# A change to a kernel

A Trainium2 kernel in Tile for eight cores. Each change is traced through the code before it is run; then its result is given, and at the end why.

## The inputs

From the reference program:

~~~python
kernel_name = 'mk_flamingo_gated_d1_seqx_r4_a3a7af'
~~~

The reference program's inputs, by name, type and shape, before any split over the cores:

~~~text
x: bfloat16 [16, 256, 256]
ctx_1024: bfloat16 [16, 256, 256]
g_xattn: bfloat16 [1]
g_ffn: bfloat16 [1]
L0_xattn_wq: bfloat16 [256, 256]
L0_xattn_wk: bfloat16 [256, 256]
L0_xattn_wv: bfloat16 [256, 256]
L0_ffn_Wg: bfloat16 [8, 256]
L0_ffn_W1: bfloat16 [8, 704, 256]
L0_ffn_W2: bfloat16 [8, 704, 256]
L0_ffn_W3: bfloat16 [8, 256, 704]
~~~

## The kernel

This version passes the check below.

~~~python
import concourse.bass as bass
from concourse import mybir
from concourse.dve_ops import TENSOR_MUL_SAT, TENSOR_SCALAR_MUL_SAT
from concourse.libnrt import ArmIdentity, fabric_of
F32 = mybir.dt.float32
BF = mybir.dt.bfloat16
FH = mybir.dt.float16
I32 = mybir.dt.int32
U32 = mybir.dt.uint32
AF = mybir.ActivationFunctionType
ALU = mybir.AluOpType
AX = mybir.AxisListType
ET = mybir.EngineType
GROUPS = [list(range(8))]
BIG = 3.0e38
def input_shard_spec():
    ax = ("core_a", "core_b", "hbm")
    return {
        "x": (ax, None, None),
        "ctx_1024": (ax, None, None),
        "L0_ffn_W1": (ax, None, None),
        "L0_ffn_W2": (ax, None, None),
        "L0_ffn_W3": (ax, None, None),
    }
def chip_arms():
    arms = {}
    for k in range(128):
        a = ArmIdentity(k, n=128)
        arms[a.logical] = a
    return arms
def kernel(tc, ins, outs):
    nc = tc.nc
    x_d, c_d = ins["x"], ins["ctx_1024"]
    w1_d, w2_d, w3_d = ins["L0_ffn_W1"], ins["L0_ffn_W2"], ins["L0_ffn_W3"]
    out_d = outs[0]
    V, A, G, T, SP = nc.vector, nc.scalar, nc.gpsimd, nc.tensor, nc.sync
    arms, fab = chip_arms(), fabric_of(None)
    def root_of(arm):
        t = arms[arm.logical - arm.logical % 8].pa
        return t, fab.reachable_engines(arm.pa.rid, arm.pa.se_id, t.rid, t.se_id)
    with tc.sbuf_pool(name="sb", bufs=1) as sb, tc.psum_pool(name="ps", bufs=1) as pp:
        def tl(name, shape, dt, **kw):
            return sb.tile(shape, dt, name=name, **kw)
        bank = [pp.tile([128, 512], F32, name=f"bank{i}") for i in range(8)]
        def bv(i, dt=F32):
            return bank[i][:] if dt == F32 else bank[i][:].bitcast(dt)
        cyc = [0, 1, 2, 3, 4, 5]
        def nxt():
            i = cyc.pop(0)
            cyc.append(i)
            return i
        with tc.manual_schedule(engines={ET.PE, ET.Activation, ET.DVE, ET.Pool}):
            wc = tl("wc", [128, 11, 256], BF, tag="r3")
            w3 = tl("w3", [128, 2, 704], BF, tag="r0")
            gx = tl("gx", [128, 2], BF)
            wg = tl("wg", [8, 256], BF)
            def warm(n, i=None):
                for _ in range(n):
                    T.matmul(bv(7)[:, 64:512] if i is None else bv(i), lhsT=zz[:, 0:128], rhs=zz[:, 0:448 if i is None else 512], start=True, stop=True)
            wqk = tl("wqk", [128, 3, 2, 256], BF, tag="r2")
            xb = tl("xb", [128, 2, 2, 256], BF)
            cb = tl("cb", [128, 2, 2, 256], BF)
            SP.dma_start(out=wc[:, 1:6, :], in_=w1_d[0, 0:640, :].rearrange("(p j) d -> p j d", j=5))
            A.dma_start(out=wc[0:64, 0, :], in_=w1_d[0, 640:704, :])
            SP.dma_start(out=wc[64:128, 0, :], in_=w2_d[0, 640:704, :])
            A.dma_start(out=wg[:], in_=ins["L0_ffn_Wg"][:, :])
            for i, nm in ((1, "L0_xattn_wk"), (0, "L0_xattn_wq")):
                (A, SP)[i].dma_start(out=wqk[:, i, :, :], in_=ins[nm][:, :].rearrange("(t p) h -> p t h", p=128))
            SP.dma_start(out=cb[:].rearrange("p b j d -> p b (j d)"), in_=c_d[:, :, :].rearrange("b (p j) d -> p b (j d)", j=2))
            A.dma_start(out=xb[:].rearrange("p b j d -> p b (j d)"), in_=x_d[:, :, :].rearrange("b (p j) d -> p b (j d)", j=2))
            A.dma_start(out=wc[:, 6:11, :], in_=w2_d[0, 0:640, :].rearrange("(p j) d -> p j d", j=5))
            A.dma_start(out=wqk[:, 2, :, :], in_=ins["L0_xattn_wv"][:, :].rearrange("(t p) h -> p t h", p=128))
            SP.dma_start(out=w3[:], in_=w3_d[0, :, :].rearrange("(t p) h -> p t h", p=128))
            cs, xs = [cb[:, b] for b in range(2)], [xb[:, b] for b in range(2)]
            idb = tl("idb", [128, 128], BF)
            idh = tl("idh", [128, 128], FH)
            ones = tl("ones", [128, 128], BF)
            tri = tl("tri", [128, 128], BF)
            io256 = tl("io256", [128, 256], BF)
            io512 = tl("io512", [128, 512], FH)
            io8 = tl("io8", [128, 8], F32)
            iof = tl("iof", [128, 512], F32, tag="q1")
            zz = tl("zz", [128, 512], BF)
            mh = tl("mh", [128, 4], F32)
            z8 = tl("z8", [128, 8], F32)
            ci = tl("ci", [128, 4], I32)
            wT = tl("wT", [128, 22, 128], BF)
            w3T = tl("w3T", [128, 6, 2, 128], BF)
            WT1 = tl("WT1", [128, 8, 1536], BF)
            WT2 = tl("WT2", [128, 8, 1280], BF)
            W3 = tl("W3", [128, 8, 1536], BF)
            ev = tl("ev", [128, 8, 2, 2, 256], BF)
            V.memset(zz[:], 0.0)
            V.memset(mh[:], -0.5)
            V.memset(z8[:], 0.0)
            for i, v in enumerate((1, 2, 256, 768)):
                V.memset(ci[:, i:i + 1], v)
            G.memset(ones[:], 1.0)
            G.affine_select(out=idb[:], in_=ones[:], compare_op=ALU.is_equal, fill=0.0, base=0,
                            pattern=[[1, 128]], channel_multiplier=-1)
            G.memset(w3T[64:128, 5, :, :], 0.0)
            G.dma_start(out=gx[:, 0:1], in_=ins["g_xattn"][:].unsqueeze(0).broadcast_to([128, 1]))
            G.dma_start(out=gx[:, 1:2], in_=ins["g_ffn"][:].unsqueeze(0).broadcast_to([128, 1]))
            G.tensor_copy(out=idh[:], in_=idb[:])
            G.affine_select(out=tri[:], in_=ones[:], compare_op=ALU.is_ge, fill=0.0, base=0,
                            pattern=[[1, 128]], channel_multiplier=-1)
            for i in range(6):
                T.matmul(bv(i), lhsT=zz[:, 0:128], rhs=zz[:], start=True, stop=True)
            gs = tl("gs", [8, 1], F32)
            wgc = tl("wgc", [8, 256], F32)
            wgh = tl("wgh", [8, 2, 256], BF)
            wgT = tl("wgT", [128, 2, 2, 8], BF)
            V.tensor_reduce(out=gs[:], in_=wg[:], axis=AX.X, op=ALU.add)
            V.tensor_scalar(out=gs[:], in0=gs[:], scalar1=-1.0 / 256, scalar2=None, op0=ALU.mult)
            V.tensor_scalar(out=wgc[:], in0=wg[:], scalar1=gs[:], scalar2=None, op0=ALU.add)
            V.tensor_copy(out=wgh[:, 0, :], in_=wgc[:])
            V.tensor_tensor(out=wgh[:, 1, :], in0=wgc[:], in1=wgh[:, 0, :], op=ALU.subtract)
            th = tl("th", [128, 2], F32)
            A.activation(out=th[:], in_=gx[:], func=AF.Tanh)
            wcoll = tc.collective(replica_groups=GROUPS, shared_outs=[WT1[:], WT2[:], W3[:]], sems=3, stream="w")
            wcc = wcoll.__enter__()
            def w_tr(blocks, p):
                for i, (t, j) in enumerate(blocks):
                    T.transpose(p[:, i * 128:(i + 1) * 128], wc[:, j, t * 128:(t + 1) * 128], idb[:])
            def w_out(eng, o0, n, p):
                eng(out=wT[:, o0:o0 + n, :].rearrange("p j q -> p (j q)"), in_=p[:, 0:n * 128])
            w_tr([(0, 0), (1, 0)] + [(0, j) for j in range(1, 6)], bv(0, BF))
            w_out(V.tensor_copy, 0, 7, bv(0, BF))
            w_tr([(1, j) for j in range(1, 6)], bv(1, BF))
            w_out(V.tensor_copy, 7, 5, bv(1, BF))
            winc1 = wcc.remote_dma_broadcast_einops(
                WT1[:], wT[:, 0:12, :].rearrange("p j q -> p (j q)"), remote_sem=wcc.sems[0], repeat="R p f -> S p R f")
            G.memset(ev[:].rearrange("p a b c d -> p (a b c d)").bitcast(F32), 0.0)
            wqkT = tl("wqkT", [128, 3, 2, 256], BF, tag="r1")
            cx = [tl(f"cx{b}", [128, 2, 2, 2, 128], BF) for b in range(2)]
            def tr_qkv(i, p):
                for ht in range(2):
                    for dt in range(2):
                        T.transpose(p[:, ht * 256 + dt * 128: ht * 256 + dt * 128 + 128],
                                    wqk[:, i, dt, ht * 128:(ht + 1) * 128], idb[:])
            def tr_cx(b, p):
                for w, src in enumerate((cs[b], xs[b])):
                    for dt in range(2):
                        for j in range(2):
                            o = ((w * 2 + dt) * 2 + j) * 128
                            T.transpose(p[:, o:o + 128], src[:, j, dt * 128:(dt + 1) * 128], idb[:])
            def cx_out(b, w, p):
                A.copy(out=cx[b][:, w, :, :, :].rearrange("p t j q -> p (t j q)"), in_=p[:, w * 512:w * 512 + 512])
            for i in (1, 0):
                tr_qkv(i, bv(2, BF)[:, i * 512:(i + 1) * 512])
            V.tensor_copy(out=wqkT[:, 0:2, :, :].rearrange("p i a b -> p (i a b)"), in_=bv(2, BF))
            warm(1, 6)
            for hl in range(2):
                for dt in range(2):
                    T.transpose(bv(6, BF)[:, (hl * 2 + dt) * 8:(hl * 2 + dt) * 8 + 8], wgh[:, hl, dt * 128:(dt + 1) * 128], idb[0:8, 0:8])
            V.tensor_copy(out=wgT[:].rearrange("p a b c -> p (a b c)"), in_=bv(6, BF)[:, 0:32])
            tr_cx(0, bv(3, BF))
            cx_out(0, 0, bv(3, BF))
            cx_out(0, 1, bv(3, BF))
            warm(1, 7)
            pm = [bv(m)[:, 0:256] for m in (1, 2)]
            for m in range(2):
                for k in range(2):
                    T.matmul(pm[m], lhsT=wqkT[:, 1, k, m * 128:(m + 1) * 128], rhs=wqkT[:, 0, k, :], start=k == 0, stop=k == 1)
            w_tr([(0, j) for j in range(6, 11)], bv(0, BF))
            w_tr([(1, j) for j in range(6, 11)], bv(7, BF))
            tr_cx(1, bv(4, BF))
            tr_qkv(2, bv(5, BF)[:, 0:512])
            st = tl("st", [128, 4, 6], F32)
            mv = tl("mv", [128, 4, 2], F32)
            rs = tl("rs", [128, 4], F32)
            ms = tl("ms", [128, 2], F32)
            Mh = tl("Mh", [128, 2, 2, 256], BF, tag="q0")
            def x_stat(*qs):
                for q in qs:
                    V.bn_stats(out=st[:, q, :], in_=xs[q // 2][:, q % 2, :])
            def x_agg(b):
                for q in (b * 2, b * 2 + 1):
                    V.bn_aggr(out=mv[:, q, :], in_=st[:, q, :])
            def x_rs(b):
                r = rs[:, b * 2:b * 2 + 2]
                V.tensor_scalar(out=r, in0=mv[:, b * 2:b * 2 + 2, 1], scalar1=1e-5, scalar2=None, op0=ALU.add)
                G.tensor_tensor(out=r, in0=r, in1=mh[:, 0:2], op=ALU.pow)
            x_stat(0)
            for m in range(2):
                V.tensor_reduce(out=ms[:, m:m + 1], in_=pm[m], axis=AX.X, op=ALU.add)
            V.tensor_scalar(out=ms[:], in0=ms[:], scalar1=-1.0 / 256, scalar2=None, op0=ALU.mult)
            for m in range(2):
                A.activation(out=Mh[:, 0, m, :], in_=pm[m], func=AF.Identity, bias=ms[:, m:m + 1])
            w_out(V.tensor_copy, 12, 5, bv(0, BF))
            for m in range(2):
                V.scalar_tensor_tensor(out=Mh[:, 1, m, :], in0=pm[m], scalar=ms[:, m:m + 1],
                                       in1=Mh[:, 0, m, :], op0=ALU.add, op1=ALU.subtract)
            cx_out(1, 0, bv(4, BF))
            A.copy(out=wqkT[:, 2, :, :].rearrange("p a b -> p (a b)"), in_=bv(5, BF)[:, 0:512])
            w_out(V.tensor_copy, 17, 5, bv(7, BF))
            winc2 = wcc.remote_dma_broadcast_einops(
                WT2[:], wT[:, 12:22, :].rearrange("p j q -> p (j q)"), remote_sem=wcc.sems[1], repeat="R p f -> S p R f")
            x_stat(1)
            x_agg(0)
            x_rs(0)
            x_stat(2)
            GW = [tl(f"GW{b}", [128, 2, 2, 256], BF) for b in range(2)]
            vv = [tl(f"vv{b}", [128, 2, 256], FH) for b in range(2)]
            pGv = []
            for b in range(2):
                pG = bv((0, 5)[b])
                for m in range(2):
                    n = 0
                    for hl in range(2):
                        for k in range(2):
                            T.matmul(pG[:, m * 256:(m + 1) * 256], lhsT=Mh[:, hl, k, m * 128:(m + 1) * 128],
                                     rhs=cx[b][:, 0, k, :, :].rearrange("p j q -> p (j q)"), start=n == 0, stop=n == 3)
                            n += 1
                pGv.append(pG.rearrange("p (m d) -> p m d", m=2))
                A.copy(out=GW[b][:, 0, :, :], in_=pGv[b])
                if b == 0:
                    cx_out(1, 1, bv(4, BF))
            def gw_lo(b):
                V.tensor_tensor(out=GW[b][:, 1, :, :], in0=pGv[b], in1=GW[b][:, 0, :, :], op=ALU.subtract)
            gw_lo(0)
            Pt = [tl(f"P{b}", [128, 2, 256], FH) for b in range(2)]
            nb = [tl(f"nb{b}", [128, 2], F32) for b in range(2)]
            sm = [tl(f"sm{b}", [128, 2], F32) for b in range(2)]
            wu = tl("wu", [128, 2, 16], BF)
            vw = [tl(f"vw{b}", [128, 2, 2, 8], FH) for b in range(2)]
            def logits(b):
                pl = [bv(i)[:, 0:256] for i in ((1, 2), (5, 0))[b]]
                for hl in range(2):
                    for j in range(2):
                        for k in range(2):
                            T.matmul(pl[j], lhsT=cx[b][:, 1, k, j, :], rhs=GW[b][:, hl, k, :], start=hl + k == 0, stop=hl + k == 2)
                return pl
            def s_red(b, pl, j):
                V.tensor_reduce(out=nb[b][:, j:j + 1], in_=pl[j], axis=AX.X, op=ALU.max)
            def s_exp(b, pl, j):
                V.scalar_tensor_tensor(out=nb[b][:, j:j + 1], in0=nb[b][:, j:j + 1], scalar=-1.0,
                                       in1=rs[:, b * 2 + j:b * 2 + j + 1], op0=ALU.mult, op1=ALU.mult)
                A.activation(out=Pt[b][:, j, :], in_=pl[j], func=AF.Exp, bias=nb[b][:, j:j + 1],
                             scale=rs[:, b * 2 + j:b * 2 + j + 1], accum_out=sm[b][:, j:j + 1])
            def vw_evac(b):
                ps = bv(6 + b)
                V.tensor_copy(out=vw[b][:, 0, :, :].rearrange("p j e -> p (j e)"), in_=ps[:, 0:16])
                V.tensor_tensor(out=vw[b][:, 1, :, :].rearrange("p j e -> p (j e)"), in0=ps[:, 0:16],
                                in1=vw[b][:, 0, :, :].rearrange("p j e -> p (j e)"), op=ALU.subtract)
            pu = bv(6)[:, 128:144]
            for m in range(2):
                n = 0
                for k in range(2):
                    for hl in range(2):
                        T.matmul(pu[:, m * 8:m * 8 + 8], lhsT=wqkT[:, 2, k, m * 128:(m + 1) * 128], rhs=wgT[:, hl, k, :],
                                 start=n == 0, stop=n == 3)
                        n += 1
            V.tensor_copy(out=wu[:, 0, :], in_=pu)
            V.tensor_tensor(out=wu[:, 1, :], in0=pu, in1=wu[:, 0, :], op=ALU.subtract)
            x_stat(3)
            pl0 = logits(0)
            s_red(0, pl0, 0)
            x_agg(1)
            s_exp(0, pl0, 0)
            x_rs(1)
            G.iota(iof[:], pattern=[[1, 512]], base=1, channel_multiplier=0,
                   allow_small_or_imprecise_dtypes=True)
            G.tensor_scalar(out=io8[:], in0=iof[:, 0:8], scalar1=-1.0, scalar2=None, op0=ALU.add)
            G.tensor_copy(out=io256[:], in_=iof[:, 0:256])
            G.tensor_copy(out=io512[:], in_=iof[:])
            gw_lo(1)
            s_red(0, pl0, 1)
            s_exp(0, pl0, 1)
            pv = [bv(3 + b) for b in range(2)]
            for b in range(2):
                for j in range(2):
                    for k in range(2):
                        T.matmul(pv[b][:, j * 256:(j + 1) * 256], lhsT=cx[b][:, 0, k, j, :], rhs=wqk[:, 2, k, :], start=k == 0, stop=k == 1)
            def vv_out(b):
                A.copy(out=vv[b][:].rearrange("p j d -> p (j d)"), in_=pv[b])
            vv_out(0)
            for b in range(2):
                ps = bv(6 + b)
                for j in range(2):
                    n = 0
                    for k in range(2):
                        for hl in range(2):
                            T.matmul(ps[:, j * 8:j * 8 + 8], lhsT=cx[b][:, 0, k, j, :], rhs=wu[:, hl, k * 8:k * 8 + 8], start=n == 0, stop=n == 3)
                            n += 1
            pl1 = logits(1)
            w3p, w3q = bv(2, BF), bv(1, BF)[:, 512:1024]
            def w3_tr(js):
                for j in js:
                    for dt in range(2):
                        o = (j * 2 + dt) * 128
                        if j < 4:
                            T.transpose(w3p[:, o:o + 128], w3[:, dt, 0:640].rearrange("p (q j) -> p j q", j=5)[:, j, :], idb[:])
                        elif j == 4:
                            T.transpose(w3q[:, o - 1024:o - 896], w3[:, dt, 0:640].rearrange("p (q j) -> p j q", j=5)[:, j, :], idb[:])
                        else:
                            T.transpose(w3q[0:64, o - 1024:o - 896], w3[:, dt, 640:704], idb[:])
            def w3_out(a, n):
                if a < 4:
                    A.copy(out=w3T[:, a:a + n, :, :].rearrange("p j t q -> p (j t q)"), in_=w3p[:, a * 256:(a + n) * 256])
                else:
                    A.copy(out=w3T[:, 4, :, :].rearrange("p t q -> p (t q)"), in_=w3q[:, 0:256])
                    A.copy(out=w3T[0:64, 5, :, :].rearrange("p t q -> p (t q)"), in_=w3q[0:64, 256:512])
            def w3_send():
                wi = wcc.remote_dma_broadcast_einops(
                    W3[:], w3T[:].rearrange("p j t q -> p (j t q)"), remote_sem=wcc.sems[2], repeat="R p f -> S p R f")
                wcc.wait_inc(wcc.sems[0], winc1, acquire=[WT1[:]])
                wcc.wait_inc(wcc.sems[1], winc2, acquire=[WT2[:]])
                wcc.wait_inc(wcc.sems[2], wi, acquire=[W3[:]])
                wcoll.__exit__(None, None, None)
            PT = [tl(f"PT{b}", [128, 2, 2, 128], FH) for b in range(2)]
            x1 = [tl(f"x1_{b}", [128, 2, 256], F32) for b in range(2)]
            xtb = [tl(f"xtb{b}", [128, 2, 256], BF) for b in range(2)]
            S = [tl(f"S{b}", [128, 2, 8, 256], BF) for b in range(2)]
            rank = [tl(f"rank{b}", [128, 24], F32) for b in range(2)]
            oh = [tl(f"oh{b}", [128, 2, 2, 8], BF) for b in range(2)]
            wts = [tl(f"wts{b}", [128, 2, 2], F32) for b in range(2)]
            po_ = [None, None]
            mx8 = [tl(f"mx8{b}", [128, 2, 8], F32) for b in range(2)]
            ix8 = [tl(f"ix8{b}", [128, 2, 8], U32) for b in range(2)]
            msk = [tl(f"msk{b}", [128, 2, 8], BF) for b in range(2)]
            posm = [tl(f"posm{b}", [128, 2, 8], F32) for b in range(2)]
            st2 = [tl(f"st2{b}", [128, 2, 6], F32) for b in range(2)]
            mv2 = [tl(f"mv2{b}", [128, 2, 2], F32) for b in range(2)]
            rs2 = [tl(f"rs2{b}", [128, 2], F32) for b in range(2)]
            nbm = [tl(f"nbm{b}", [128, 2], F32) for b in range(2)]
            nbi = [tl(f"nbi{b}", [128, 2, 8], I32) for b in range(2)]
            bas = [tl(f"bas{b}", [128, 8], F32) for b in range(2)]
            def st_scale(b, j):
                V.reciprocal(out=sm[b][:, j:j + 1], in_=sm[b][:, j:j + 1])
                V.tensor_scalar(out=Pt[b][:, j, :], in0=Pt[b][:, j, :], scalar1=sm[b][:, j:j + 1], scalar2=th[:, 0:1],
                                op0=ALU.mult, op1=ALU.mult)
            pPT = bv(1, FH)[:, 0:512]
            def st_tr(b, j):
                for kt in range(2):
                    T.transpose(pPT[:, j * 256 + kt * 128:j * 256 + kt * 128 + 128], Pt[b][:, j, kt * 128:(kt + 1) * 128], idh[:])
            def st_pt(b, j, eng):
                eng(out=PT[b][:, j, :, :].rearrange("p a c -> p (a c)"), in_=pPT[:, j * 256:j * 256 + 256])
            def st_pv(b):
                po = bv((3, 5)[b]).rearrange("p (j d) -> p j d", j=2)
                po_[b] = po
                ps = bv(6 + b)
                for j in range(2):
                    o = ps[:, 16 + j * 8:24 + j * 8]
                    n = 0
                    for k in range(2):
                        for hl in range(2):
                            T.matmul(o, lhsT=cx[b][:, 1, k, j, :], rhs=wgT[:, hl, k, :], start=n == 0, stop=False)
                            n += 1
                    for kt in range(2):
                        for hl in range(2):
                            n += 1
                            T.matmul(o, lhsT=PT[b][:, j, kt, :], rhs=vw[b][:, hl, kt, :], start=False, stop=n == 8)
                for j in range(2):
                    T.matmul(po[:, j, :], lhsT=idb[:], rhs=xs[b][:, j, :], start=True, stop=False)
                    for kt in range(2):
                        T.matmul(po[:, j, :], lhsT=PT[b][:, j, kt, :], rhs=vv[b][:, kt, :], start=False, stop=kt == 1)
            def st_top(b):
                ps = bv(6 + b)
                for j in range(2):
                    V.max(out=mx8[b][:, j, :], in_=ps[:, 16 + j * 8:24 + j * 8])
                for j in range(2):
                    V.max_index(out=ix8[b][:, j, :], in_max=mx8[b][:, j, :], in_values=ps[:, 16 + j * 8:24 + j * 8])
            def st_oh(b):
                V.tensor_tensor(out=oh[b][:], in0=io8[:].unsqueeze(1).unsqueeze(1).broadcast_to([128, 2, 2, 8]),
                                in1=ix8[b][:, :, 0:2].unsqueeze(3).broadcast_to([128, 2, 2, 8]), op=ALU.is_equal)
                V.tensor_tensor(out=msk[b][:], in0=oh[b][:, :, 0, :], in1=oh[b][:, :, 1, :], op=ALU.add)
            def st_rank(b):
                ps = bv(6 + b)
                T.matmul(ps[:, 32:40], lhsT=tri[:], rhs=msk[b][:, 0, :], start=True, stop=True)
                T.matmul(ps[:, 40:48], lhsT=tri[:], rhs=msk[b][:, 1, :], start=True, stop=False)
                T.matmul(ps[:, 40:48], lhsT=ones[:], rhs=msk[b][:, 0, :], start=False, stop=True)
                for j in range(2):
                    T.matmul(ps[:, 48:56], lhsT=ones[:], rhs=msk[b][:, j, :], start=j == 0, stop=j == 1)
            def st_stat(b):
                for j in range(2):
                    V.bn_stats(out=st2[b][:, j, :], in_=po_[b][:, j, :])
            def st_agg(b):
                for j in range(2):
                    V.bn_aggr(out=mv2[b][:, j, :], in_=st2[b][:, j, :])
                V.tensor_scalar(out=rs2[b][:], in0=mv2[b][:, :, 1], scalar1=1e-5, scalar2=None, op0=ALU.add)
                G.tensor_tensor(out=rs2[b][:], in0=rs2[b][:], in1=mh[:, 0:2], op=ALU.pow)
            def st_pos(b):
                ps = bv(6 + b)
                V.tensor_tensor(out=posm[b][:], in0=ps[:, 32:48].rearrange("p (j e) -> p j e", j=2), in1=msk[b][:], op=ALU.mult)
                V.tensor_scalar(out=nbi[b][:, 0, :], in0=ps[:, 48:56], scalar1=1.0, scalar2=None, op0=ALU.max)
            def st_rcopy(b):
                A.copy(out=rank[b][:], in_=bv(6 + b)[:, 32:56])
            def st_nbm(b):
                V.scalar_tensor_tensor(out=nbm[b][:], in0=mv2[b][:, :, 0], scalar=-1.0, in1=rs2[b][:], op0=ALU.mult, op1=ALU.mult)
            def st_xtb(b, js=(0, 1)):
                for j in js:
                    A.activation(out=xtb[b][:, j, :], in_=po_[b][:, j, :], func=AF.Identity, bias=nbm[b][:, j:j + 1], scale=rs2[b][:, j:j + 1])
            def st_x1(b):
                A.copy(out=x1[b][:], in_=po_[b])
            def st_bas(b):
                cnt = rank[b][:, 16:24]
                V.tensor_tensor_scan(out=bas[b][:], data0=cnt, data1=z8[:], initial=0.0, op0=ALU.add, op1=ALU.add)
                V.tensor_tensor(out=bas[b][:], in0=bas[b][:], in1=cnt, op=ALU.subtract)
                V.tensor_copy(out=nbi[b][:, 1, :], in_=bas[b][:])
                V.scalar_tensor_tensor(out=wts[b][:], in0=mx8[b][:, :, 0:2], scalar=th[:, 1:2],
                                       in1=rs2[b][:].unsqueeze(2).broadcast_to([128, 2, 2]), op0=ALU.mult, op1=ALU.mult)
            def st_S(b, eng, es):
                for e in es:
                    for j in range(2):
                        eng.tensor_scalar(out=S[b][:, j, e, :], in0=io256[:], scalar1=posm[b][:, j, e:e + 1], scalar2=None, op0=ALU.is_equal)
            why = "a group has 256 tokens and 512 pairs"
            _, cr = nc.values_load_multi_w_load_instructions(
                ci[0:1, 0:4], engines=(ET.PE, ET.Activation, ET.DVE), min_val=1, max_val=768, skip_runtime_bounds_check_because=why)
            c1, c2, c256, c768 = cr
            def load_regs(b, row, engines, lo, hi):
                r = []
                for i in range(2):
                    _, q = nc.values_load_multi_w_load_instructions(
                        nbi[b][0:1, row, i * 4:i * 4 + 4], engines=engines, min_val=lo, max_val=hi, skip_runtime_bounds_check_because=why)
                    r += list(q)
                return r
            def set_shapes(b, en):
                n = load_regs(b, 0, (en.engine,), 1, 256)
                for i in (0, 4):
                    if en is T:
                        T.move_shape([T.shape_register(b * 8 + i + q) for q in range(4)],
                                     [[(c1, n[i + q]), (c1, c1), (c1, c1), (c1, c1)] for q in range(4)])
                    else:
                        en.move_shape([en.shape_register(b * 16 + i + q) for q in range(4)],
                                      [[(c1, n[i + q]), (c256, c2), (c1, c1), (c1, c1)] for q in range(4)])
                        en.move_shape([en.shape_register(b * 16 + 8 + i + q) for q in range(4)],
                                      [[(c1, n[i + q]), (c768, c2), (c1, c1), (c1, c1)] for q in range(4)])
            hp = [tl(f"h{e}", [128, 6, 3, 256], BF, tag=f"r{e}") for e in range(4)]
            hs = [hp[e // 3][:, :, e % 3, :] for e in range(12)]
            yT = [tl(f"yT{b}", [128, 2, 768], BF) for b in range(2)]
            Sw = [tl(f"Sw{b}", [128, 2, 2, 512], BF, tag="Sw") for b in range(2)]
            swT = [tl(f"swT{b}", [128, 4, 2, 128], BF, tag=f"q{b}") for b in range(2)]
            yv = [tl(f"yv{b}", [128, 4, 256], BF) for b in range(2)]
            pos = [tl(f"pos{b}", [128, 2, 2], F32) for b in range(2)]
            tmp = tl("tmp", [128, 2, 2, 8], F32)
            xgs = {}
            def gather(g, e, bk=None, full=False):
                Rn = T.shape_register(g * 8 + e)
                p = bv(nxt() if bk is None else bk).rearrange("p (t n) -> p t n", t=2)
                for dt in range(2):
                    for j in range(2):
                        T.matmul(p[:, dt, :].shape_from_register(Rn), lhsT=xtb[g][:, j, dt * 128:(dt + 1) * 128],
                                 rhs=S[g][:, j, e, :].shape_from_register(Rn), start=j == 0, stop=j == 1)
                xg = tl("xg", [128, 2, 256], BF, tag="xg", bufs=8)
                R = A.shape_register(g * 16 + e)
                if full:
                    A.copy(out=xg[:], in_=p)
                else:
                    A.activation(out=xg[:].shape_from_register(R), in_=p.shape_from_register(R), func=AF.Copy)
                xgs[g, e] = xg
            def ffn_m(g, e, up):
                Rn = T.shape_register(g * 8 + e)
                xg = xgs[g, e]
                h = hs[(g * 8 + e) % 12]
                for pr in range(3):
                    p = bv(nxt()).rearrange("p (q n) -> p q n", q=2)
                    for q in range(2):
                        i = pr * 2 + q
                        for k in range(2):
                            if i == 5:
                                lw = WT1[:, e, k * 128 + 64 * up:k * 128 + 64 * up + 128]
                            elif up:
                                lw = WT2[:, e, (k * 5 + i) * 128:(k * 5 + i + 1) * 128]
                            else:
                                lw = WT1[:, e, (2 + k * 5 + i) * 128:(3 + k * 5 + i) * 128]
                            T.matmul(p[:, q, :].shape_from_register(Rn), lhsT=lw, rhs=xg[:, k, :].shape_from_register(Rn), start=k == 0, stop=k == 1)
                    hv = h[:, pr * 2:pr * 2 + 2, 0:256]
                    if up:
                        R2 = V.shape_register(g * 16 + 8 + e)
                        V.custom_op(TENSOR_MUL_SAT, out=hv.shape_from_register(R2), in0=p.shape_from_register(V.shape_register(g * 16 + e)),
                                    in1=hv.shape_from_register(R2), s0=BIG, s1=-BIG)
                    else:
                        A.activation(out=hv.shape_from_register(A.shape_register(g * 16 + 8 + e)),
                                     in_=p.shape_from_register(A.shape_register(g * 16 + e)), func=AF.Silu)
            def gate(g, e):
                ffn_m(g, e, 0)
            def up(g, e):
                ffn_m(g, e, 1)
            ysem = tc.alloc_semaphore("ysem")
            def ffn_b(g, es, base):
                for e in es:
                    Rn = T.shape_register(g * 8 + e)
                    Wv = W3[:, e, :].rearrange("p (j t q) -> p j t q", t=2, q=128)
                    i = nxt()
                    p = bv(i).rearrange("p (t n) -> p t n", t=2)
                    for dt in range(2):
                        for blk in range(6):
                            T.matmul(p[:, dt, :].shape_from_register(Rn), lhsT=Wv[:, blk, dt, :],
                                     rhs=hs[(g * 8 + e) % 12][:, blk, 0:256].shape_from_register(Rn), start=blk == 0, stop=blk == 5)
                    with tc.tile_critical(name="y_out", done={(ysem, 1): [bank[i], yT[g]]}):
                        V.custom_op(TENSOR_SCALAR_MUL_SAT, out=yT[g][:, :, bass.ds(base[e], 256)].shape_from_register(V.shape_register(g * 16 + 8 + e)),
                                    in0=p.shape_from_register(V.shape_register(g * 16 + e)),
                                    s0=1.0, s1=1.0, imm2=BIG).then_inc(ysem, 1)
            def sw_pos(g):
                t = rank[g][:, 0:16].rearrange("p (j e) -> p j e", j=2)
                V.tensor_tensor(out=t, in0=t, in1=bas[g][:].unsqueeze(1).broadcast_to([128, 2, 8]), op=ALU.add)
                V.tensor_tensor(out=tmp[:], in0=t.unsqueeze(2).broadcast_to([128, 2, 2, 8]), in1=oh[g][:], op=ALU.mult)
                V.tensor_reduce(out=pos[g][:], in_=tmp[:], axis=AX.X, op=ALU.add)
            def sw_build(g, j):
                for k in range(2):
                    V.tensor_scalar(out=Sw[g][:, k, j, :], in0=io512[:], scalar1=pos[g][:, j, k:k + 1], scalar2=wts[g][:, j, k:k + 1],
                                    op0=ALU.is_equal, op1=ALU.mult)
            def sw_tr(g, engs):
                for hf in range(2):
                    p = bv(nxt())
                    for s in range(2):
                        for j in range(2):
                            c = (s * 2 + j) * 128
                            for k in range(2):
                                T.matmul(p[:, c:c + 128], lhsT=Sw[g][:, k, j, (hf * 2 + s) * 128:(hf * 2 + s + 1) * 128], rhs=idb[:],
                                         start=k == 0, stop=k == 1)
                    engs[hf](out=swT[g][:, hf * 2:hf * 2 + 2, :, :].rearrange("p a b c -> p (a b c)"), in_=p)
            def y_tr(g):
                for hf in range(2):
                    p = bv(nxt(), BF)[:, 0:512]
                    for s in range(2):
                        for dt in range(2):
                            T.transpose(p[:, (s * 2 + dt) * 128:(s * 2 + dt + 1) * 128],
                                        yT[g][:, dt, (hf * 2 + s) * 128:(hf * 2 + s + 1) * 128], idb[:])
                    (A.copy if hf == 0 else V.tensor_copy)(out=yv[g][:, hf * 2:hf * 2 + 2, :].rearrange("p a b -> p (a b)"), in_=p)
            def combine(g, j):
                po = bv(nxt())[:, 0:256]
                for s in range(4):
                    T.matmul(po, lhsT=swT[g][:, s, j, :], rhs=yv[g][:, s, :], start=s == 0, stop=s == 3)
                res = tl(f"res{g}_{j}", [128, 256], BF)
                V.tensor_tensor(out=res[:], in0=po, in1=x1[g][:, j, :], op=ALU.add)
                return res
            ov = out_d[:, :, :].rearrange("(r b) (p j) d -> b j p r d", b=2, j=2)
            def send(g, pieces):
                res = [combine(g, j) for j in range(2)]
                for arm in tc.SwitchCoreId([ET.Pool], n=128):
                    r = arm.logical % 8
                    t, m = root_of(arm)
                    for j, p0, p1, sem in pieces:
                        cc.remote_dma(ev[p0:p1, r, g, j, :], res[j][p0:p1, :], remote_sem=cc.sems[sem],
                                      pid=t.pnc, routing_id=t.rid, dma_engine_mask=m)
                    if r == 0:
                        tot = sum(bin(root_of(arms[arm.logical + q])[1]).count("1") for q in range(8))
                        for j, p0, p1, sem in pieces:
                            cc.wait_inc(cc.sems[sem], tot, acquire=[ev[p0:p1, :, g, j, :]])
                for j, p0, p1, sem in pieces:
                    SP.dma_start(out=ov[g, j][p0:p1], in_=ev[p0:p1, :, g, j, :])
            st_scale(0, 0)
            vw_evac(0)
            st_scale(0, 1)
            st_tr(0, 0)
            w3_tr(range(0, 4))
            st_tr(0, 1)
            w3_tr((4, 5))
            st_pt(0, 0, A.copy)
            vv_out(1)
            w3_out(0, 1)
            s_red(1, pl1, 0)
            st_pt(0, 1, V.tensor_copy)
            s_exp(1, pl1, 0)
            s_red(1, pl1, 1)
            vw_evac(1)
            s_exp(1, pl1, 1)
            dum = tl("dum", [128, 2], F32)
            A.activation(out=dum[:], in_=th[:], func=AF.Silu)
            st_pv(0)
            st_top(0)
            st_oh(0)
            st_scale(1, 0)
            st_rank(0)
            st_tr(1, 0)
            st_stat(0)
            st_agg(0)
            warm(2)
            st_pos(0)
            st_S(0, V, (0,))
            st_S(0, G, (6,))
            st_scale(1, 1)
            st_tr(1, 1)
            set_shapes(0, T)
            w3_out(1, 1)
            set_shapes(0, A)
            st_rcopy(0)
            st_nbm(0)
            st_xtb(0)
            st_S(0, V, (1,))
            for j in range(2):
                st_pt(1, j, V.tensor_copy)
            st_x1(0)
            warm(3)
            gather(0, 0, 0)
            gather(0, 1, 4)
            w3_out(2, 2)
            w3_out(4, 2)
            w3_send()
            st_pv(1)
            st_S(0, V, (2, 3))
            st_top(1)
            st_oh(1)
            st_stat(1)
            st_agg(1)
            cyc[:] = [6, 1, 2, 0, 4, 3]
            with tc.collective(replica_groups=GROUPS, shared_outs=[ev[:]], sems=6, stream="o") as cc:
                for e in range(8):
                    gate(0, e)
                    if e < 6:
                        gather(0, e + 2)
                    if e == 0:
                        st_rank(1)
                        st_pos(1)
                        st_S(0, V, (4, 5))
                        st_nbm(1)
                        st_S(0, V, (7,))
                        st_S(1, G, range(0, 8))
                    if e == 2:
                        st_rcopy(1)
                        set_shapes(1, T)
                        st_xtb(1, (0,))
                        st_bas(0)
                        set_shapes(0, V)
                        sw_pos(0)
                    if e == 3:
                        st_xtb(1, (1,))
                    if e == 5:
                        base = load_regs(0, 1, (ET.DVE,), 0, 512)
                    if e == 6:
                        set_shapes(1, A)
                cyc.append(7)
                up(0, 0)
                gather(1, 0)
                up(0, 1)
                st_x1(1)
                cyc.append(5)
                up(0, 2)
                gate(1, 0)
                set_shapes(1, V)
                up(0, 3)
                gather(1, 1)
                up(0, 4)
                gate(1, 1)
                up(0, 5)
                gather(1, 2)
                up(0, 6)
                gate(1, 2)
                up(0, 7)
                gather(1, 3)
                up(1, 0)
                gate(1, 3)
                up(1, 1)
                up(1, 2)
                up(1, 3)
                ffn_b(0, (0, 1), base)
                st_bas(1)
                gather(1, 4)
                ffn_b(0, (2, 3), base)
                gate(1, 4)
                gather(1, 5)
                ffn_b(0, (4, 5), base)
                gate(1, 5)
                ffn_b(0, (6, 7), base)
                sw_build(0, 0)
                sw_build(0, 1)
                up(1, 4)
                gather(1, 6)
                sw_tr(0, (A.copy, A.copy))
                y_tr(0)
                up(1, 5)
                gate(1, 6)
                gather(1, 7)
                sw_pos(1)
                up(1, 6)
                send(0, ((0, 0, 128, 0), (1, 0, 128, 1)))
                gate(1, 7)
                sw_build(1, 0)
                sw_build(1, 1)
                base = load_regs(1, 1, (ET.DVE,), 0, 512)
                up(1, 7)
                ffn_b(1, (0, 1, 2, 3), base)
                sw_tr(1, (A.copy, A.copy))
                ffn_b(1, (4, 5, 6, 7), base)
                warm(3, nxt())
                y_tr(1)
                warm(2, nxt())
                send(1, ((0, 0, 64, 2), (0, 64, 128, 3), (1, 0, 64, 4), (1, 64, 128, 5)))
~~~

## The check

Each version is built for the chip and then run in the instruction-level simulator with its race detector on. The run must end, and the outputs must be finite and agree with the reference within bounds. A version can fail by a data race, a semaphore race, a deadlock, NaN or inf, wrong values, a read of memory that it has not written, or a refusal by the build. The simulator fills memory that was never written with NaN and refuses most reads of bytes that still belong to an earlier tile. Tile gives a tile its slot at its first write; tiles of one tag take their slots in the order in which the code first writes them, while other ready work may be reordered; a deadlock over slots is found when the kernel is built.

## Change 1, to the kernel above

~~~diff
--- before.py
+++ after.py
@@ -61,14 +61,14 @@
             xb = tl("xb", [128, 2, 2, 256], BF)
             cb = tl("cb", [128, 2, 2, 256], BF)
             SP.dma_start(out=wc[:, 1:6, :], in_=w1_d[0, 0:640, :].rearrange("(p j) d -> p j d", j=5))
+            A.dma_start(out=wg[:], in_=ins["L0_ffn_Wg"][:, :])
             A.dma_start(out=wc[0:64, 0, :], in_=w1_d[0, 640:704, :])
-            SP.dma_start(out=wc[64:128, 0, :], in_=w2_d[0, 640:704, :])
-            A.dma_start(out=wg[:], in_=ins["L0_ffn_Wg"][:, :])
-            for i, nm in ((1, "L0_xattn_wk"), (0, "L0_xattn_wq")):
-                (A, SP)[i].dma_start(out=wqk[:, i, :, :], in_=ins[nm][:, :].rearrange("(t p) h -> p t h", p=128))
+            A.dma_start(out=wc[64:128, 0, :], in_=w2_d[0, 640:704, :])
+            for i, nm in ((0, "L0_xattn_wq"), (1, "L0_xattn_wk")):
+                (SP, A)[i].dma_start(out=wqk[:, i, :, :], in_=ins[nm][:, :].rearrange("(t p) h -> p t h", p=128))
             SP.dma_start(out=cb[:].rearrange("p b j d -> p b (j d)"), in_=c_d[:, :, :].rearrange("b (p j) d -> p b (j d)", j=2))
             A.dma_start(out=xb[:].rearrange("p b j d -> p b (j d)"), in_=x_d[:, :, :].rearrange("b (p j) d -> p b (j d)", j=2))
-            A.dma_start(out=wc[:, 6:11, :], in_=w2_d[0, 0:640, :].rearrange("(p j) d -> p j d", j=5))
+            SP.dma_start(out=wc[:, 6:11, :], in_=w2_d[0, 0:640, :].rearrange("(p j) d -> p j d", j=5))
             A.dma_start(out=wqk[:, 2, :, :], in_=ins["L0_xattn_wv"][:, :].rearrange("(t p) h -> p t h", p=128))
             SP.dma_start(out=w3[:], in_=w3_d[0, :, :].rearrange("(t p) h -> p t h", p=128))
             cs, xs = [cb[:, b] for b in range(2)], [xb[:, b] for b in range(2)]
@@ -107,14 +107,11 @@
             for i in range(6):
                 T.matmul(bv(i), lhsT=zz[:, 0:128], rhs=zz[:], start=True, stop=True)
             gs = tl("gs", [8, 1], F32)
-            wgc = tl("wgc", [8, 256], F32)
+            wgc = tl("wgc", [8, 256], BF)
             wgh = tl("wgh", [8, 2, 256], BF)
             wgT = tl("wgT", [128, 2, 2, 8], BF)
-            V.tensor_reduce(out=gs[:], in_=wg[:], axis=AX.X, op=ALU.add)
-            V.tensor_scalar(out=gs[:], in0=gs[:], scalar1=-1.0 / 256, scalar2=None, op0=ALU.mult)
-            V.tensor_scalar(out=wgc[:], in0=wg[:], scalar1=gs[:], scalar2=None, op0=ALU.add)
-            V.tensor_copy(out=wgh[:, 0, :], in_=wgc[:])
-            V.tensor_tensor(out=wgh[:, 1, :], in0=wgc[:], in1=wgh[:, 0, :], op=ALU.subtract)
+            A.activation(out=wgc[:], in_=wg[:], func=AF.Identity, scale=-1.0 / 256, accum_out=gs[:])
+            A.activation(out=wgh[:, 0, :], in_=wg[:], func=AF.Identity, bias=gs[:])
             th = tl("th", [128, 2], F32)
             A.activation(out=th[:], in_=gx[:], func=AF.Tanh)
             wcoll = tc.collective(replica_groups=GROUPS, shared_outs=[WT1[:], WT2[:], W3[:]], sems=3, stream="w")
@@ -150,13 +147,14 @@
                 tr_qkv(i, bv(2, BF)[:, i * 512:(i + 1) * 512])
             V.tensor_copy(out=wqkT[:, 0:2, :, :].rearrange("p i a b -> p (i a b)"), in_=bv(2, BF))
             warm(1, 6)
+            tr_cx(0, bv(3, BF))
+            cx_out(0, 0, bv(3, BF))
+            cx_out(0, 1, bv(3, BF))
+            V.scalar_tensor_tensor(out=wgh[:, 1, :], in0=wg[:], scalar=gs[:], in1=wgh[:, 0, :], op0=ALU.add, op1=ALU.subtract)
             for hl in range(2):
                 for dt in range(2):
                     T.transpose(bv(6, BF)[:, (hl * 2 + dt) * 8:(hl * 2 + dt) * 8 + 8], wgh[:, hl, dt * 128:(dt + 1) * 128], idb[0:8, 0:8])
             V.tensor_copy(out=wgT[:].rearrange("p a b c -> p (a b c)"), in_=bv(6, BF)[:, 0:32])
-            tr_cx(0, bv(3, BF))
-            cx_out(0, 0, bv(3, BF))
-            cx_out(0, 1, bv(3, BF))
             warm(1, 7)
             pm = [bv(m)[:, 0:256] for m in (1, 2)]
             for m in range(2):
@@ -284,7 +282,7 @@
                             T.matmul(ps[:, j * 8:j * 8 + 8], lhsT=cx[b][:, 0, k, j, :], rhs=wu[:, hl, k * 8:k * 8 + 8], start=n == 0, stop=n == 3)
                             n += 1
             pl1 = logits(1)
-            w3p, w3q = bv(2, BF), bv(1, BF)[:, 512:1024]
+            w3p, w3q = bv(4, BF), bv(1, BF)[:, 0:512]
             def w3_tr(js):
                 for j in js:
                     for dt in range(2):
@@ -330,12 +328,12 @@
                 V.reciprocal(out=sm[b][:, j:j + 1], in_=sm[b][:, j:j + 1])
                 V.tensor_scalar(out=Pt[b][:, j, :], in0=Pt[b][:, j, :], scalar1=sm[b][:, j:j + 1], scalar2=th[:, 0:1],
                                 op0=ALU.mult, op1=ALU.mult)
-            pPT = bv(1, FH)[:, 0:512]
+            pPT = [[bv(i, FH)[:, 0:256] for i in q] for q in ((1, 2), (2, 0))]
             def st_tr(b, j):
                 for kt in range(2):
-                    T.transpose(pPT[:, j * 256 + kt * 128:j * 256 + kt * 128 + 128], Pt[b][:, j, kt * 128:(kt + 1) * 128], idh[:])
+                    T.transpose(pPT[b][j][:, kt * 128:kt * 128 + 128], Pt[b][:, j, kt * 128:(kt + 1) * 128], idh[:])
             def st_pt(b, j, eng):
-                eng(out=PT[b][:, j, :, :].rearrange("p a c -> p (a c)"), in_=pPT[:, j * 256:j * 256 + 256])
+                eng(out=PT[b][:, j, :, :].rearrange("p a c -> p (a c)"), in_=pPT[b][j])
             def st_pv(b):
                 po = bv((3, 5)[b]).rearrange("p (j d) -> p j d", j=2)
                 po_[b] = po
@@ -543,65 +541,63 @@
                     SP.dma_start(out=ov[g, j][p0:p1], in_=ev[p0:p1, :, g, j, :])
             st_scale(0, 0)
             vw_evac(0)
-            st_scale(0, 1)
             st_tr(0, 0)
-            w3_tr(range(0, 4))
-            st_tr(0, 1)
-            w3_tr((4, 5))
             st_pt(0, 0, A.copy)
             vv_out(1)
-            w3_out(0, 1)
+            st_scale(0, 1)
+            st_tr(0, 1)
             s_red(1, pl1, 0)
             st_pt(0, 1, V.tensor_copy)
             s_exp(1, pl1, 0)
             s_red(1, pl1, 1)
+            s_exp(1, pl1, 1)
             vw_evac(1)
-            s_exp(1, pl1, 1)
             dum = tl("dum", [128, 2], F32)
             A.activation(out=dum[:], in_=th[:], func=AF.Silu)
             st_pv(0)
             st_top(0)
             st_oh(0)
-            st_scale(1, 0)
+            w3_tr(range(6))
             st_rank(0)
-            st_tr(1, 0)
             st_stat(0)
             st_agg(0)
             warm(2)
             st_pos(0)
             st_S(0, V, (0,))
             st_S(0, G, (6,))
-            st_scale(1, 1)
-            st_tr(1, 1)
             set_shapes(0, T)
-            w3_out(1, 1)
+            w3_out(0, 2)
             set_shapes(0, A)
             st_rcopy(0)
             st_nbm(0)
             st_xtb(0)
+            st_scale(1, 0)
+            st_scale(1, 1)
             st_S(0, V, (1,))
+            warm(2)
             for j in range(2):
+                st_tr(1, j)
                 st_pt(1, j, V.tensor_copy)
             st_x1(0)
-            warm(3)
             gather(0, 0, 0)
-            gather(0, 1, 4)
+            gather(0, 1, 2)
             w3_out(2, 2)
             w3_out(4, 2)
             w3_send()
-            st_pv(1)
             st_S(0, V, (2, 3))
-            st_top(1)
-            st_oh(1)
-            st_stat(1)
-            st_agg(1)
-            cyc[:] = [6, 1, 2, 0, 4, 3]
+            cyc[:] = [6, 3, 1, 0, 2, 4]
             with tc.collective(replica_groups=GROUPS, shared_outs=[ev[:]], sems=6, stream="o") as cc:
                 for e in range(8):
                     gate(0, e)
                     if e < 6:
                         gather(0, e + 2)
                     if e == 0:
+                        st_pv(1)
+                        st_top(1)
+                        st_oh(1)
+                        st_stat(1)
+                        st_agg(1)
+                    if e == 1:
                         st_rank(1)
                         st_pos(1)
                         st_S(0, V, (4, 5))
~~~

### Trace

1. The diff, hunk by hunk.
- Loads: `wg`, both halves of `wc[:, 0, :]`, `wqk[:, 0/1]` and `wc[:, 6:11]` change queue or order between SP and A.
- Gate weights: `wgc` becomes BF. Five V instructions become two A activations, with the low half built later by V.
- The `wgh` transposes into bank 6 move after `cx_out(0, 1, ...)`.
- `w3p` moves from bank 2 to bank 4, and `w3q` to columns 0:512 of bank 1.
- `pPT` becomes a table: b=0 uses banks 1, 2 and b=1 uses banks 2, 0.
- The middle section is reordered. `gather(0, 1)` uses bank 2, `cyc` becomes `[6, 3, 1, 0, 2, 4]`, `st_pv(1)`..`st_agg(1)` move into e == 0, and the old e == 0 body moves to e == 1.

2. Loads. With `(SP, A)[i]`, i=0 is wq on SP and i=1 is wk on A, and each writes its own `wqk[:, i]`. Each source still matches its slice: `w2_d[0, 640:704]` goes to partitions 64:128 of block 0, `w2_d[0, 0:640]` to blocks 6..10. Could a consumer have relied on queue order? The Trainium skill says completion is not FIFO per issuing engine, but no wait here is hand-written for these loads. Tile derives the waits from the tile accesses such as `T.transpose(..., wc[:, j, ...])`, whichever queue carried the load.

3. Gate arithmetic. `A.activation(out=wgc, in_=wg, func=AF.Identity, scale=-1.0 / 256, accum_out=gs[:])` gives gs = sum(-wg/256), the negated mean. The scaling is a power of two, so the BF `wgc` adds no rounding in the normal range, and `gs` is F32. Does the accumulator output need a zeroed target? `sm` is filled the same way by `s_exp` from an unwritten tile, with a narrow FH main output, and the instruction writes it out. `wgh[:, 0]` = bf16(wg + gs). `V.scalar_tensor_tensor(in0=wg, scalar=gs, in1=wgh[:, 0], op0=add, op1=subtract)` gives (wg + gs) - hi, the old low half. All operands start at partition 0 in SBUF, and `gs` is a legal [8,1] F32 scalar.
- Does another line read `wgc`? Its only other readers were the three removed ones, so the dtype change reaches nothing.

4. Is `wgh[:, 1]` written before its transposes? The V instruction stands directly above the `for hl` loop. Bank 6 was last written by `warm(1, 6)`, which precedes the transposes on PE. `wgT` is first read in the `pu` matmuls, far below the copy out of bank 6.

5. Banks 1 and 2 for b=0. `st_tr(0, 0)` writes bank 1 bytes 0..511, where `pl0[0]` lay; `s_exp(0, pl0, 0)` has read it, and `Pt[0][:, 0]`, its result, feeds the transpose. `st_tr(0, 1)` writes bank 2 (`pl0[1]`), read by `s_exp(0, pl0, 1)` above. `st_pt(0, 0, A.copy)` and `st_pt(0, 1, V.tensor_copy)` read 256 FH columns from the matching bank.

6. The W3 transposes. Bank 4 held `pv[1]`. Is it drained? `vv_out(1)` stands before `w3_tr(range(6))`. For j=0 the offsets are 0, 128; for j=3 they are 768, 896, ending at 1024 BF, exactly one bank. For j=4, 5, `o - 1024` runs 0..511 in bank 1, over `pPT[0][0]`, already copied by `st_pt(0, 0, A.copy)`.
- Readers: `w3_out(0, 2)` takes 0:512, `w3_out(2, 2)` takes 512:1024, and `w3_out(4, 2)` takes 256 columns on 128 partitions and 256 on 64. All six blocks reach `w3T`; the upper half of block 5 has G's memset. All three calls precede `w3_send()`.

7. Banks for b=1. `st_tr(1, 0)` writes bank 2 after `st_pt(0, 1)` emptied it. `st_tr(1, 1)` writes bank 0, where `pl1[1]` lay; it needs `st_scale(1, 1)`, which needs `s_exp(1, pl1, 1)`, the last reader. In the `for j` loop each transpose is followed by its own copy. Then `gather(0, 0, 0)` and `gather(0, 1, 2)` take banks 0 and 2, both read out.

8. The cycle. The trips give gate(0,0): 6, 3, 1; gather(0,2): 0; gate(0,1): 2, 4, 6; gather(0,3): 3; gate(0,2): 1, 0, 2. Bank 6 held the b=0 ranks, read by `st_pos(0)` and `st_rcopy(0)`. Bank 3 held `po_[0]`, read by `st_stat(0)`, `st_xtb(0)`, `st_x1(0)`. Banks 1 and 4 were read by `w3_out`. All stand before the loop.
- Banks 5 and 7 stay out: `cyc.append(7)` follows `st_rcopy(1)` at e == 2, and `cyc.append(5)` follows `st_x1(1)`. So the moved `st_pv(1)` finds banks 5 and 7 free of gate traffic. Its bank 5 predecessor `pl1[0]` was read by `s_exp(1, pl1, 0)`, and `vw_evac(1)` has read bank 7 columns 0:16.

9. Could a `start=True` break an open accumulation? It clears the bits of the whole bank on the written quadrants. In `st_pv(1)` the groups for j=0 and j=1 run one after the other in bank 7, then in bank 5. `warm(2)` clears bank 7 bits only between complete groups, and writes columns 64:512, leaving 0:16. PE runs matmuls in program order, so no open sum is cut.

10. The shift to e == 1. Is S[0] ready for each gather? gather(0,2) at e=0 and gather(0,3) at e=1 use `st_S(0, V, (2, 3))`, issued before the loop. gather(0,4) at e=2 and gather(0,5) at e=3 use `(4, 5)`, issued at the end of e=1. gather(0,6) uses G's copy and gather(0,7) at e=5 the e=1 write. At e == 2, `st_rcopy(1)`, `set_shapes(1, T)` and `st_xtb(1, (0,))` need ranks, `nbi[1]` and `nbm[1]`, all from e == 1; `rs2[1]` comes from e == 0.

11. Can the reordered queues form a cycle? Each producer is emitted before its consumer, and PE, A, V and G keep that order. Example: PE st_tr(1,0) waits for V `st_scale(1, 0)`; V's earlier `st_S(0, V, (0,))` waits for `st_pos(0)`, whose PE input `st_rank(0)` lies earlier. `st_agg(1)` on Pool already followed `w3_send`, so the remote waits block nothing that the send needs; every core sends before its first gate.
- Slots: `hp` r0 replaces `w3`, whose last reader `w3_tr` precedes gate(0,0). The `xg` tag has 8 slots, and the ninth, gather(1,0), follows `up(0, 0)`.

12. Forecast. No fault was found. The riskiest new access is `st_tr(1, 1)` into bank 0, closed by `st_scale(1, 1)` depending on `s_exp(1, pl1, 1)`; next is `w3p` in bank 4, closed by `vv_out(1)`. The version is expected to pass.

Verdict before the run: it passes the check (chance of passing: 87 in 100).

### Result

The version passed the check.

## Why change 1 passed

A near version read memory that it had not written, or went out of bounds:

~~~text
concourse.bass_interp.WorkerFailure: Worker process crashed during simulation: 6 (exit code 1), 7 (exit code 1)
Worker 6 raised RuntimeError: Attempt to read data for sbuf tensor S0_379 (id: 63) accessed memory that's uninitialized
(The other workers' errors are in this exception's `raised`, and on stderr.)
~~~

From that version to this one:

~~~diff
--- before.py
+++ after.py
@@ -585,4 +585,5 @@
             w3_out(4, 2)
             w3_send()
+            st_S(0, V, (2, 3))
             cyc[:] = [6, 3, 1, 0, 2, 4]
             with tc.collective(replica_groups=GROUPS, shared_outs=[ev[:]], sems=6, stream="o") as cc:
@@ -592,5 +593,4 @@
                         gather(0, e + 2)
                     if e == 0:
-                        st_S(0, V, (2, 3))
                         st_pv(1)
                         st_top(1)
~~~

The weakest place is the order of writes to `S[0]` against the gathers that read it. In the loop, `gather(0, e + 2)` stands above `if e == 0:`. The first trip therefore issues `gather(0, 2)`, whose `rhs=S[g][:, j, e, :]` reads slice 2, before anything in the e == 0 body.

This version keeps `st_S(0, V, (2, 3))` between `w3_send()` and the loop, so slices 2 and 3 have a writer ahead of `gather(0, 2)` and `gather(0, 3)`. The next pair, `st_S(0, V, (4, 5))`, now sits in the e == 1 body and is first read by `gather(0, 4)` on trip e = 2. Slice 6 is written by G before the loop, and slice 7 on trip 1 for trip 5.

The near version had the (2, 3) call inside the e == 0 body, after the gather. Its message names `S0_379`, the tile `S0`, as uninitialized. The message gives no instruction, but only the gathers read `S[0]`, and in the near version `gather(0, 2)` is the only one issued ahead of its slice's writer. Slice 3 would still have been written in time for trip 1.

The deciding rule, from the code and the message: a dependency tracked from earlier accesses cannot make a read wait for a write issued after it, and the simulator refuses unwritten bytes in a matmul operand such as `S[0]` here.

On a chip. No chip run of this version is shown, and a pass in the simulator leaves that open.

The trace in hindsight. The forecast was right. Step 10 decided it: it listed each gather against the call that writes its slice and found `st_S(0, V, (2, 3))` before the loop, which is exactly what the near version lacked. Its slice and trip numbers recount correctly, as do the bank sequence of step 8 and the offsets of step 6. One count is false: step 3 says that `wgc` had three removed readers, but of the three removed instructions that name it one writes it and two read it (the `V.tensor_copy` and the `V.tensor_tensor`). The step's conclusion, that the dtype change reaches no other line, stands. Step 12 ranked `st_tr(1, 1)` into bank 0 as the riskiest access, while the near run points to the `S[0]` slices. The result settles, for the simulator, the doubts over the accumulator output `gs` in step 3 and over a queue cycle in step 11.

To carry over. When one-hot builds are moved into or between trips of a loop that prefetches with `gather(0, e + 2)`, list for each slice the trip and line of its writer and of its first reader, counting that the gather stands above the trip's `if` bodies.
